# A change to a kernel

A Trainium2 kernel in Tile for eight cores. Each change is traced through the code before it is run; then its result is given, and at the end why.

## The inputs

From the reference program:

~~~python
kernel_name = 'mk_xattn_seq_d1_seqx_r4_64a91f'
~~~

The reference program's inputs, by name, type and shape, before any split over the cores:

~~~text
x: bfloat16 [16, 112, 320]
ctx_2048: bfloat16 [16, 375, 512]
fside_S_0: bfloat16 [112]
L0_xattn_W_q: bfloat16 [320, 320]
L0_xattn_W_k: bfloat16 [512, 320]
L0_xattn_W_v: bfloat16 [512, 320]
L0_xattn_W_k_ip: bfloat16 [512, 320]
L0_xattn_W_v_ip: bfloat16 [512, 320]
L0_xattn_W_out: bfloat16 [320, 320]
L0_xattn_b_out: bfloat16 [320]
~~~

## The kernel

This version passes the check below.

~~~python
from contextlib import ExitStack
from concourse import mybir
from concourse.libnrt import (
    PhysicalAddress,
    get_dma_mask_from_physical,
    logical_to_physical_core_id,
)
F32 = mybir.dt.float32
BF = mybir.dt.bfloat16
ACT = mybir.ActivationFunctionType
ALU = mybir.AluOpType
AX = mybir.AxisListType
ET = mybir.EngineType
S, C, E, H, DH, T, NIP = 112, 320, 512, 20, 16, 371, 4
TB = 124
NT = (124, 124, 123)
VW_ = 21
CH = 4
CW = CH * S
CS = (128, 128, 64)
LSC = 2.0 ** 20
GROUPS = [list(range(8))]
def input_shard_spec():
    b8 = ("core_a", "core_b", "hbm")
    return {"x": (b8, None, None), "ctx_2048": (b8, None, None)}
def kernel(tc, ins, outs):
    nc = tc.nc
    x, ctx, fside = ins["x"], ins["ctx_2048"], ins["fside_S_0"]
    W = {k: ins["L0_xattn_" + k] for k in ("W_q", "W_k", "W_v", "W_k_ip", "W_v_ip", "W_out", "b_out")}
    out = outs[0]
    PE, V, A, G, SP = nc.tensor, nc.vector, nc.scalar, nc.gpsimd, nc.sync
    with ExitStack() as st:
        sb = st.enter_context(tc.sbuf_pool(name="sb", bufs=1))
        ps_s = st.enter_context(tc.psum_pool(name="ps_s", bufs=2))
        ps_y = st.enter_context(tc.psum_pool(name="ps_y", bufs=3))
        ps_r = st.enter_context(tc.psum_pool(name="ps_r", bufs=1))
        def t(shape, dt, name):
            return sb.tile(shape, dt, name=name)
        def bank(kind, shape, dt=F32):
            return {"s": ps_s, "y": ps_y, "r": ps_r}[kind].tile(shape, dt, name=kind)
        cx = [t([TB, 3, E], BF, f"cx{b}") for b in range(2)]
        ip_sb = t([8, E], BF, "ip_sb")
        wk = t([128, 4, C], BF, "wk")
        wv = t([128, 4, C + 8], BF, "wv")
        wki = t([128, 4, C], BF, "wki")
        wvi = t([128, 4, C], BF, "wvi")
        wq = t([80, 4, C], BF, "wq")
        wo = t([128, 3, C], BF, "wo")
        x_sb = t([S, 2, C], BF, "x_sb")
        bb = t([1, C], BF, "bb")
        fs_b = t([S, 1], BF, "fs_b")
        fs = t([S, 1], F32, "fs")
        wz = t([128, 512], BF, "wz")
        ident = t([128, 128], BF, "ident")
        m8 = t([128, 8], F32, "m8")
        m2 = t([128, 2], F32, "m2")
        sel = t([128, CH, CH], BF, "sel")
        onr = t([1, S], BF, "onr")
        NPT, NPR = 4, 3
        PT = [t([TB, 3, CW + 16], BF, f"PT{i}") for i in range(NPT)]
        PR = [t([TB, 3, CW + 16], BF, f"PR{i}") for i in range(NPR)]
        kT = [t([128, 3, 3 * TB + 4], BF, f"kT{b}") for b in range(2)]
        qb = [t([128, 3, 2, S], BF, f"qb{b}") for b in range(2)]
        va = [t([TB, 3, H, VW_], BF, f"va{b}") for b in range(2)]
        gat = [t([S, 7, C], BF, f"gat{b}") for b in range(2)]
        cT = [t([128, 4, 3 * TB], BF, f"cT{b}") for b in range(2)]
        U = [[t([TB, 3 * TB], BF, f"U{b}{i}") for i in range(3)] for b in range(2)]
        xT = t([80, 4, 2 * S], BF, "xT")
        qT = t([128, 3, 2 * S], BF, "qT")
        ipn = t([8, E], BF, "ipn")
        sq = t([8, E], F32, "sq")
        n2 = t([8, 1], F32, "n2")
        ipT = t([128, 4, 8], BF, "ipT")
        bdk = t([128, 3, 2, 8, 4], BF, "bdk")
        bdv = t([128, 3, 2, 8, 4], BF, "bdv")
        nsv = t([S, 2, H], F32, "nsv")
        rs = [t([S, H, VW_], F32, f"rs{b}") for b in range(2)]
        ez = [t([S, H], F32, f"ez{b}") for b in range(2)]
        rz = [t([S, H], F32, f"rz{b}") for b in range(2)]
        at = [t([S, H, DH], BF, f"at{b}") for b in range(2)]
        aT = [t([128, 3, S], BF, f"aT{b}") for b in range(2)]
        aip = t([S, 2, 80], F32, "aip")
        VWt = [t([80, C], BF, f"VW{b}") for b in range(2)]
        osb = [t([S, C], BF, f"osb{b}") for b in range(2)]
        oview = out.rearrange("(r b) s c -> b s r c", b=2)
        def w512(w):
            return w[:, :].rearrange("(k p) c -> p k c", p=128)
        R = {}
        held = {}
        def setup():
            cv = [ctx[b, 0:372, :].rearrange("(p j) e -> p j e", j=3) for b in range(2)]
            A.preload_act_table_set("natural_log_exp_and_others")
            SP.dma_start(out=cx[0][:, 0, :], in_=cv[0][:, 0, :])
            SP.dma_start(out=cx[0][:, 1:3, :], in_=cv[0][:, 1:3, :])
            SP.dma_start(out=x_sb[:, 0, :], in_=x[0, :, :])
            SP.dma_start(out=wq[:], in_=W["W_q"][:, :].rearrange("(k p) c -> p k c", p=80))
            for b in range(2):
                SP.dma_start(out=ip_sb[4 * b:4 * b + 4, :], in_=ctx[b, 371:375, :])
            SP.dma_start(out=wk[:], in_=w512(W["W_k"]))
            SP.dma_start(out=x_sb[:, 1, :], in_=x[1, :, :])
            SP.dma_start(out=wv[:, :, 0:C], in_=w512(W["W_v"]))
            SP.dma_start(out=cx[1][:], in_=cv[1])
            SP.dma_start(out=wki[:], in_=w512(W["W_k_ip"]))
            SP.dma_start(out=wvi[:], in_=w512(W["W_v_ip"]))
            SP.dma_start(out=wo[:, 0:2, :], in_=W["W_out"][0:256, :].rearrange("(k p) c -> p k c", p=128))
            SP.dma_start(out=wo[0:64, 2, :], in_=W["W_out"][256:320, :])
            V.memset(wz[:], 0.0)
            pz = bank("y", [128, 512])
            for _ in range(4):
                PE.matmul(pz[:], lhsT=wz[:, 0:128], rhs=wz[:], start=True, stop=True)
            G.memset(ident[:], 1.0)
            G.affine_select(out=ident[:], in_=ident[:], pattern=[[-1, 128]], compare_op=ALU.is_equal,
                            fill=0.0, base=0, channel_multiplier=1)
            G.memset(m8[:], DH ** -0.5)
            G.affine_select(out=m8[:], in_=m8[:], pattern=[[-16, 8]], compare_op=ALU.is_ge,
                            fill=0.0, base=0, channel_multiplier=1)
            G.affine_select(out=m8[:], in_=m8[:], pattern=[[16, 8]], compare_op=ALU.is_ge,
                            fill=0.0, base=15, channel_multiplier=-1)
            V.tensor_reduce(out=m2[:], in_=m8[:].rearrange("p (k s) -> p s k", s=2), axis=AX.X, op=ALU.add)
            G.dma_start(out=fs_b[:], in_=fside[:].unsqueeze(1))
            G.dma_start(out=bb[:], in_=W["b_out"][:].unsqueeze(0))
            for p_ in PT + PR:
                G.memset(p_[:, :, CW:CW + 16], 0.0)
            for b in range(2):
                G.memset(va[b][:, :, :, 16:17], 1.0)
                G.memset(kT[b][:, :, 3 * TB:], 0.0)
            G.memset(sel[:], 0.0)
            G.memset(sel[:].rearrange("p a b -> p (a b)")[:, 0:CH * CH:CH + 1], 1.0)
            G.memset(onr[:], 1.0)
            G.memset(gat[0][:].bitcast(F32), 0.0)
            G.memset(gat[1][:].bitcast(F32), 0.0)
            held["cc"] = st.enter_context(tc.collective(replica_groups=GROUPS, shared_outs=[g[:] for g in gat], sems=2))
            G.tensor_copy(out=fs[:], in_=fs_b[:])
        def ctr_half(b, pc, half, js=(0, 1, 2)):
            for j in js:
                for k in (2 * half, 2 * half + 1):
                    PE.transpose(pc[half][:, k % 2, j * TB:(j + 1) * TB], cx[b][:, j, 128 * k:128 * (k + 1)], ident[0:TB, 0:TB])
        def cev(b, pc, half, eng):
            (V.tensor_copy if eng is V else A.copy)(out=cT[b][:, 2 * half:2 * half + 2, :], in_=pc[half][:])
        def xtrans(b, kind="y"):
            bs = slice(b * S, (b + 1) * S)
            px = bank(kind, [80, 4, S], BF)
            for k in range(4):
                PE.transpose(px[:, k, :], x_sb[:, b, 80 * k:80 * k + 80], ident[0:S, 0:S])
            V.tensor_copy(out=xT[:, :, bs], in_=px[:])
        def qproj(b, kind="y"):
            bs = slice(b * S, (b + 1) * S)
            pq = bank(kind, [128, 3, S])
            for i in range(3):
                for k in range(4):
                    PE.matmul(pq[0:CS[i], i, :], lhsT=wq[:, k, 128 * i:128 * i + CS[i]], rhs=xT[:, k, bs],
                              start=k == 0, stop=k == 3)
            A.copy(out=qT[:, 0:2, bs], in_=pq[:, 0:2, :])
            A.copy(out=qT[0:64, 2, bs], in_=pq[0:64, 2, :])
        def qblk(b, eng, i0, i1):
            bs = slice(b * S, (b + 1) * S)
            n, m = CS[i0], i1 - i0
            eng.tensor_tensor(out=qb[b][0:n, i0:i1], in0=qT[0:n, i0:i1, bs].unsqueeze(2).broadcast_to([n, m, 2, S]),
                              in1=m2[0:n, :].unsqueeze(1).unsqueeze(3).broadcast_to([n, m, 2, S]), op=ALU.mult)
        def kproj(b, i, kind="y"):
            pk = bank(kind, [128, 3 * TB])
            for k in range(4):
                PE.matmul(pk[0:CS[i]], lhsT=wk[:, k, 128 * i:128 * i + CS[i]], rhs=cT[b][:, k, :], start=k == 0, stop=k == 3)
            A.copy(out=kT[b][0:CS[i], i, 0:3 * TB], in_=pk[0:CS[i]])
        def gram(b, i, kind="y"):
            pg = held["pg", b, i] = bank(kind, [TB, 3 * TB])
            for k in range(4):
                PE.matmul(pg[:, i * TB:], lhsT=cT[b][:, k, i * TB:(i + 1) * TB], rhs=cT[b][:, k, i * TB:], start=k == 0, stop=k == 3)
        def gevac(b, i):
            pg = held["pg", b, i]
            V.tensor_copy(out=U[b][i][:, i * TB:(i + 1) * TB], in_=pg[:, i * TB:(i + 1) * TB])
            if i < 2:
                A.mul(out=U[b][i][:, (i + 1) * TB:], in_=pg[:, (i + 1) * TB:], mul=2.0)
        def gram_(b, i):
            gram(b, i)
            gevac(b, i)
        def vproj(b, j, kind="y"):
            pv = bank(kind, [TB, C + 8])
            for k in range(4):
                PE.matmul(pv[:], lhsT=cT[b][:, k, j * TB:(j + 1) * TB], rhs=wv[:, k, :], start=k == 0, stop=k == 3)
            A.copy(out=va[b][:, j, :, 0:16], in_=pv[:, 0:C].rearrange("p (h d) -> p h d", d=16))
            V.tensor_copy(out=va[b][:, j, :, 17:21], in_=pv[:, C + 4 * b:C + 4 * b + 4].unsqueeze(1).broadcast_to([TB, H, 4]))
        def ip_sq():
            A.activation(out=sq[:], in_=ip_sb[:], func=ACT.Square, accum_out=n2[:])
        def ip_ln():
            V.tensor_scalar(out=n2[:], in0=n2[:], scalar1=1e-24, scalar2=None, op0=ALU.max)
            A.activation(out=n2[:], in_=n2[:], func=ACT.Ln, scale=LSC)
            A.activation(out=n2[:], in_=n2[:], func=ACT.Exp, scale=-0.5)
        def ip_nrm():
            V.tensor_scalar(out=ipn[:], in0=ip_sb[:], scalar1=n2[:], scalar2=0.5 * LSC, op0=ALU.mult, op1=ALU.mult)
        def ip_trans(kind="y"):
            pt = bank(kind, [128, 8, 8], BF)
            for k in range(4):
                PE.transpose(pt[:, k, :], ip_sb[:, 128 * k:128 * (k + 1)], ident[0:8, 0:8])
                PE.transpose(pt[:, 4 + k, :], ipn[:, 128 * k:128 * (k + 1)], ident[0:8, 0:8])
            V.tensor_copy(out=wv[:, :, C:C + 8], in_=pt[:, 4:8, :])
            V.tensor_copy(out=ipT[:], in_=pt[:, 0:4, :])
        def ip_kv(wt, bd, kind="y"):
            pk = bank(kind, [128, 3, 2, 4])
            for i in range(3):
                for k in range(4):
                    PE.matmul(pk[0:CS[i], i], lhsT=wt[:, k, 128 * i:128 * i + CS[i]], rhs=ipT[:, k, :], start=k == 0, stop=k == 3)
            for i in range(3):
                n, nh = CS[i], CS[i] // 16
                V.tensor_tensor(out=bd[0:n, i, :, 0:nh, :], in0=pk[0:n, i].unsqueeze(2).broadcast_to([n, 2, nh, 4]),
                                in1=m8[0:n, 0:nh].unsqueeze(1).unsqueeze(3).broadcast_to([n, 2, nh, 4]), op=ALU.mult)
        def ip_score(b, kind="y"):
            pa = bank(kind, [S, 80])
            for i in range(3):
                n, nh = CS[i], CS[i] // 16
                PE.matmul(pa[:, 32 * i:32 * i + 4 * nh], lhsT=qT[0:n, i, b * S:(b + 1) * S], rhs=bdk[0:n, i, b, 0:nh, :], start=True, stop=True)
            V.tensor_copy(out=aip[:, b, :], in_=pa[:])
        def ip_vw(b, kind="y"):
            pw = bank(kind, [80, C])
            for i in range(3):
                n, nh = CS[i], CS[i] // 16
                PE.matmul(pw[32 * i:32 * i + 4 * nh, :], lhsT=bdv[0:n, i, b, 0:nh, :], rhs=wo[0:n, i, :], start=True, stop=True)
            A.mul(out=VWt[b][:], in_=pw[:], mul=DH ** 0.5)
        seq = [(b, c) for b in range(2) for c in range(5)]
        def score(ns, js):
            tiles = {n: bank("s", [128, 2, 512]) for n in ns}
            for j in js:
                o = (j - js[0]) * 2 * S
                for n in ns:
                    b, c = seq[n]
                    for p in range(2):
                        r = 64 * (c % 2) + 32 * p
                        PE.matmul(tiles[n][:, p, o:o + 2 * S], lhsT=kT[b][r:r + 32, c // 2, j * TB:j * TB + 128],
                                  rhs=qb[b][r:r + 32, c // 2, :, :], start=True, stop=True)
            for n in ns:
                for j in js:
                    o = (j - js[0]) * 2 * S
                    A.activation(out=PT[n % NPT][0:NT[j], j, 0:CW].rearrange("p (a f) -> p a f", a=2),
                                 in_=tiles[n][0:NT[j], :, o:o + 2 * S], func=ACT.Exp)
        def ymul(n, j, kind="y"):
            b, c = seq[n]
            P_, Q_ = PT[n % NPT], PR[n % NPR]
            y_ = bank(kind, [128, 512])
            for i2 in range(j + 1):
                PE.matmul(y_[0:NT[j], 0:CW], lhsT=U[b][i2][0:NT[i2], j * TB:j * TB + NT[j]],
                          rhs=P_[0:NT[i2], i2, 0:CW], start=i2 == 0, stop=i2 == j)
            V.tensor_tensor(out=Q_[0:NT[j], j, 0:CW], in0=y_[0:NT[j], 0:CW], in1=P_[0:NT[j], j, 0:CW], op=ALU.mult)
        def pv_(n):
            b, c = seq[n]
            for hh in range(CH):
                h = CH * c + hh
                for j in range(3):
                    PE.matmul(R[b][:, h * VW_:(h + 1) * VW_], lhsT=PT[n % NPT][0:NT[j], j, hh * S:hh * S + 128],
                              rhs=va[b][0:NT[j], j, h, :], start=j == 0, stop=j == 2)
        def presum(n):
            Q_ = PR[n % NPR]
            G.tensor_tensor(out=Q_[:, 0, 0:CW], in0=Q_[:, 0, 0:CW], in1=Q_[:, 1, 0:CW], op=ALU.add)
            G.tensor_tensor(out=Q_[0:NT[2], 0, 0:CW], in0=Q_[0:NT[2], 0, 0:CW], in1=Q_[0:NT[2], 2, 0:CW], op=ALU.add)
        def nsq(n, js, first=True, last=True):
            if first:
                held["q"] = bank("y", [128, CH])
            for j in js:
                for hh in range(CH):
                    PE.matmul(held["q"][:], lhsT=PR[n % NPR][0:NT[j], j, hh * S:hh * S + 128], rhs=sel[0:NT[j], hh, :],
                              start=first and j == js[0] and hh == 0, stop=last and j == js[-1] and hh == CH - 1)
        def nsq_out(n):
            b, c = seq[n]
            V.tensor_copy(out=nsv[:, b, CH * c:CH * c + CH], in_=held["q"][0:S, :])
        tl = [dict() for _ in range(2)]
        def tail_r(b, h0, h1):
            A.copy(out=rs[b][:, h0:h1], in_=R[b][0:S, h0 * VW_:h1 * VW_].rearrange("p (h w) -> p h w", w=VW_))
        def tail_ez(b, h0, h1):
            z = rs[b][:, h0:h1, 16]
            V.scalar_tensor_tensor(out=ez[b][:, h0:h1], in0=z, scalar=1e-24, in1=z, op0=ALU.mult, op1=ALU.mult)
        def tail_rz(b, h0, h1):
            V.reciprocal(out=rz[b][:, h0:h1], in_=rs[b][:, h0:h1, 16])
        def tail_a(b, h0, h1, eng):
            eng.tensor_tensor(out=at[b][:, h0:h1], in0=rs[b][:, h0:h1, 0:16],
                              in1=rz[b][:, h0:h1].unsqueeze(2).broadcast_to([S, h1 - h0, DH]), op=ALU.mult)
        def tail_w(b, h0, h1, src):
            d = tl[b]
            if "w" not in d:
                d["w"] = t([S, H], F32, f"w{b}")
            V.tensor_tensor(out=d["w"][:, h0:h1], in0=src, in1=ez[b][:, h0:h1], op=ALU.max)
        def tail_ln(b):
            w_ = tl[b]["w"]
            A.activation(out=w_[:], in_=w_[:], func=ACT.Ln, scale=LSC)
            A.activation(out=w_[:], in_=w_[:], func=ACT.Exp, scale=-0.5)
        def tail_at(b, i0, i1):
            pa = bank("y", [128, 3, S], BF)
            for i in range(i0, i1):
                PE.transpose(pa[0:CS[i], i, :], at[b][:, 8 * i:8 * i + CS[i] // 16, :], ident[0:S, 0:S])
            if i0 == 0:
                A.copy(out=aT[b][:, 0:2, :], in_=pa[:, 0:2, :])
            if i1 == 3:
                A.copy(out=aT[b][0:64, 2, :], in_=pa[0:64, 2, :])
        def tail_c1(b):
            d = tl[b]
            fu = d["fu"] = t([S, H, 4], F32, f"fu{b}")
            V.tensor_tensor(out=fu[:], in0=rs[b][:, :, 17:21], in1=d["w"][:].unsqueeze(2).broadcast_to([S, H, 4]), op=ALU.mult)
        def tail_c2(b):
            fu = tl[b]["fu"]
            V.tensor_tensor(out=fu[:], in0=fu[:], in1=aip[:, b, :].rearrange("p (h n) -> p h n", n=4), op=ALU.add)
        def tail_c3(b):
            d = tl[b]
            mx = d["mx"] = t([S, H], F32, f"mx{b}")
            V.tensor_reduce(out=mx[:], in_=d["fu"][:], axis=AX.X, op=ALU.max)
        def tail_c4(b):
            d = tl[b]
            fu = d["fu"]
            V.tensor_tensor(out=fu[:], in0=fu[:], in1=d["mx"][:].unsqueeze(2).broadcast_to([S, H, 4]), op=ALU.subtract)
        def tail_ex(b):
            fu = tl[b]["fu"]
            A.activation(out=fu[:], in_=fu[:], func=ACT.Exp)
        def tail_d1(b):
            d = tl[b]
            sm = d["sm"] = t([S, H], F32, f"sm{b}")
            V.tensor_reduce(out=sm[:], in_=d["fu"][:], axis=AX.X, op=ALU.add)
        def tail_d2(b):
            sm = tl[b]["sm"]
            V.reciprocal(out=sm[:], in_=sm[:])
        def tail_d3(b):
            d = tl[b]
            pb = d["pb"] = t([S, H, 4], BF, f"pb{b}")
            V.scalar_tensor_tensor(out=pb[:], in0=d["fu"][:], scalar=fs[:], in1=d["sm"][:].unsqueeze(2).broadcast_to([S, H, 4]),
                                   op0=ALU.mult, op1=ALU.mult)
        def tail_pt(b, kind="y"):
            d = tl[b]
            pp = bank(kind, [80, S], BF)
            PE.transpose(pp[:], d["pb"][:], ident[0:S, 0:S])
            pbT = d["pbT"] = t([80, S], BF, f"pbT{b}")
            V.tensor_copy(out=pbT[:], in_=pp[:])
        def tail_o(b):
            po = tl[b]["po"] = bank("s", [S, C])
            PE.matmul(po[:], lhsT=ident[0:S, 0:S], rhs=x_sb[:, b, :], start=True, stop=False)
            PE.matmul(po[:], lhsT=onr[:], rhs=bb[:], start=False, stop=False)
        def tail_oa(b, i0, i1):
            for i in range(i0, i1):
                PE.matmul(tl[b]["po"][:], lhsT=aT[b][0:CS[i], i, :], rhs=wo[0:CS[i], i, :], start=False, stop=False)
        def tail_e(b):
            d = tl[b]
            po = d["po"]
            PE.matmul(po[:], lhsT=d["pbT"][:], rhs=VWt[b][:], start=False, stop=True)
            if b == 0:
                A.copy(out=osb[b][:], in_=po[:])
            else:
                V.tensor_copy(out=osb[b][:], in_=po[:])
        def send(b):
            cc = held["cc"]
            recv = cc.sems[b]
            for arm in tc.SwitchCoreId([ET.Pool]):
                base = arm.logical - arm.logical % 8
                rank = arm.logical % 8
                phys = [logical_to_physical_core_id(base + r, arm.node_id_4, trn_type="TRN2") for r in range(8)]
                assert phys[rank] == arm.pa.phys
                if rank == 0:
                    cc.wait_entry_barrier(synchronizes=[gat[b][:]])
                    n = sum(bin(get_dma_mask_from_physical(phys[r], phys[0])).count("1") for r in range(1, 8))
                    cc.wait_inc(recv, n, acquire=[gat[b][:]])
                else:
                    pa = PhysicalAddress.from_phys(phys[0], node_id=arm.node_id_4)
                    cc.remote_dma(gat[b][:, rank - 1, :], osb[b][:], remote_sem=recv, pid=pa.pnc, routing_id=pa.rid,
                                  dma_engine_mask=get_dma_mask_from_physical(phys[rank], phys[0]))
            SP.dma_start(out=oview[b][:, 0, :], in_=osb[b][:])
            SP.dma_start(out=oview[b][:, 1:8, :], in_=gat[b][:])
        with tc.manual_schedule(engines={ET.PE, ET.DVE, ET.Activation, ET.Pool, ET.SP}):
            setup()
            pt = bank("s", [128, 2, 1024], BF)
            pc0 = [pt[:, h_, 0:6 * TB].rearrange("p (k f) -> p k f", k=2) for h_ in range(2)]
            ctr_half(0, pc0, 0, (0,))
            ctr_half(0, pc0, 1, (0,))
            ctr_half(0, pc0, 0, (1, 2))
            cev(0, pc0, 0, V)
            ctr_half(0, pc0, 1, (1, 2))
            cev(0, pc0, 1, A)
            ip_sq()
            xtrans(0)
            gram(0, 0)
            qproj(0)
            ip_ln()
            qblk(0, V, 0, 2)
            kproj(0, 0, "r")
            gevac(0, 0)
            ip_nrm()
            gram(0, 1)
            gram(0, 2)
            xtrans(1)
            gevac(0, 1)
            gevac(0, 2)
            qproj(1)
            score((0, 1), (0, 1))
            qblk(0, V, 2, 3)
            ip_trans()
            qblk(1, G, 0, 2)
            qblk(1, G, 2, 3)
            vproj(0, 0, "r")
            vproj(0, 1)
            vproj(0, 2)
            score((0, 1), (2,))
            def f_ct1(half):
                if half == 0:
                    held["pc"] = [bank("y", [128, 2, 3 * TB], BF) for i in range(2)]
                ctr_half(1, held["pc"], half)
                cev(1, held["pc"], half, (V, A)[half])
            fill = {
                (0, 0): lambda: kproj(0, 1),
                (0, 2): lambda: f_ct1(0),
                (0, 3): lambda: f_ct1(1),
                (1, 0): lambda: score((2, 3), (0, 1)),
                (1, 1): lambda: kproj(0, 2),
                (1, 2): lambda: kproj(1, 0),
                (1, 3): lambda: score((2, 3), (2,)),
                (2, 0): lambda: gram_(1, 0),
                (2, 2): lambda: gram_(1, 1),
                (3, 0): lambda: (score((4,), (0, 1)), score((4,), (2,))),
                (3, 1): lambda: gram_(1, 2),
                (3, 2): lambda: vproj(1, 0),
                (4, 0): lambda: score((5, 6), (0, 1)),
                (4, 1): lambda: vproj(1, 1),
                (4, 2): lambda: vproj(1, 2),
                (4, 3): lambda: (tail_r(0, 0, 20), score((5, 6), (2,))),
                (5, 0): lambda: kproj(1, 1),
                (5, 1): lambda: (tail_ez(0, 0, 20), tail_rz(0, 0, 20), tail_a(0, 0, 20, G)),
                (5, 2): lambda: ip_kv(wki, bdk),
                (5, 3): lambda: ip_score(0),
                (6, 0): lambda: (tail_w(0, 0, 20, nsv[:, 0, :]), score((7, 8), (0, 1))),
                (6, 1): lambda: (tail_ln(0), kproj(1, 2)),
                (6, 2): lambda: (tail_c1(0), ip_kv(wvi, bdv)),
                (6, 3): lambda: (tail_c2(0), score((7, 8), (2,))),
                (7, 0): lambda: (tail_c3(0), ip_score(1)),
                (7, 1): lambda: tail_c4(0),
                (7, 2): lambda: (tail_at(0, 0, 3), tail_ex(0)),
                (7, 3): lambda: tail_d1(0),
                (8, 0): lambda: (score((9,), (0, 1)), score((9,), (2,)), tail_d2(0)),
                (8, 1): lambda: tail_d3(0),
                (8, 2): lambda: ip_vw(0),
                (8, 3): lambda: (tail_pt(0), tail_r(1, 0, 16)),
            }
            for n in range(9):
                def slot(k):
                    if (n, k) in fill:
                        fill[n, k]()
                if n % 5 == 0:
                    R[n // 5] = bank("r", [128, 512])
                ymul(n, 0)
                slot(0)
                ymul(n, 1)
                slot(1)
                pv_(n)
                slot(2)
                ymul(n, 2)
                if n > 0:
                    nsq(n - 1, (0,))
                    nsq_out(n - 1)
                presum(n)
                slot(3)
            ymul(9, 0)
            tail_ez(1, 0, 16)
            tail_rz(1, 0, 16)
            tail_a(1, 0, 16, G)
            ymul(9, 1)
            tail_o(1)
            ymul(9, 2)
            pv_(9)
            tail_r(1, 16, 20)
            nsq(8, (0,))
            nsq_out(8)
            tail_w(1, 0, 16, nsv[:, 1, 0:16])
            tail_at(1, 0, 2)
            nsq(9, (0, 1), last=False)
            nsq(9, (2,), first=False)
            tail_ez(1, 16, 20)
            tail_w(1, 16, 20, held["q"][0:S, :])
            tail_ln(1)
            ip_vw(1)
            tail_rz(1, 16, 20)
            tail_a(1, 16, 20, V)
            tail_oa(1, 0, 2)
            tail_at(1, 2, 3)
            tail_c1(1)
            tail_c2(1)
            tail_c3(1)
            tail_c4(1)
            tail_ex(1)
            tail_o(0)
            tail_oa(0, 0, 3)
            tail_e(0)
            send(0)
            tail_oa(1, 2, 3)
            tail_d1(1)
            tail_d2(1)
            tail_d3(1)
            tail_pt(1)
            tail_e(1)
            send(1)
~~~

## The check

Each version is built for the chip and then run in the instruction-level simulator with its race detector on. The run must end, and the outputs must be finite and agree with the reference within bounds. A version can fail by a data race, a semaphore race, a deadlock, NaN or inf, wrong values, a read of memory that it has not written, or a refusal by the build. The simulator fills memory that was never written with NaN and refuses most reads of bytes that still belong to an earlier tile. Tile gives a tile its slot at its first write; tiles of one tag take their slots in the order in which the code first writes them, while other ready work may be reordered; a deadlock over slots is found when the kernel is built.

## Change 1, to the kernel above

~~~diff
--- before.py
+++ after.py
@@ -32,12 +32,11 @@
     with ExitStack() as st:
         sb = st.enter_context(tc.sbuf_pool(name="sb", bufs=1))
         ps_s = st.enter_context(tc.psum_pool(name="ps_s", bufs=2))
-        ps_y = st.enter_context(tc.psum_pool(name="ps_y", bufs=3))
-        ps_r = st.enter_context(tc.psum_pool(name="ps_r", bufs=1))
+        ps_y = st.enter_context(tc.psum_pool(name="ps_y", bufs=4))
         def t(shape, dt, name):
             return sb.tile(shape, dt, name=name)
         def bank(kind, shape, dt=F32):
-            return {"s": ps_s, "y": ps_y, "r": ps_r}[kind].tile(shape, dt, name=kind)
+            return {"s": ps_s, "y": ps_y}[kind].tile(shape, dt, name=kind)
         cx = [t([TB, 3, E], BF, f"cx{b}") for b in range(2)]
         ip_sb = t([8, E], BF, "ip_sb")
         wk = t([128, 4, C], BF, "wk")
@@ -73,8 +72,9 @@
         ipT = t([128, 4, 8], BF, "ipT")
         bdk = t([128, 3, 2, 8, 4], BF, "bdk")
         bdv = t([128, 3, 2, 8, 4], BF, "bdv")
-        nsv = t([S, 2, H], F32, "nsv")
-        rs = [t([S, H, VW_], F32, f"rs{b}") for b in range(2)]
+        RW = CH * VW_ + CH
+        rs = t([S, 10, RW], F32, "rs")
+        w = [t([S, H], F32, f"w{b}") for b in range(2)]
         ez = [t([S, H], F32, f"ez{b}") for b in range(2)]
         rz = [t([S, H], F32, f"rz{b}") for b in range(2)]
         at = [t([S, H, DH], BF, f"at{b}") for b in range(2)]
@@ -158,7 +158,7 @@
             eng.tensor_tensor(out=qb[b][0:n, i0:i1], in0=qT[0:n, i0:i1, bs].unsqueeze(2).broadcast_to([n, m, 2, S]),
                               in1=m2[0:n, :].unsqueeze(1).unsqueeze(3).broadcast_to([n, m, 2, S]), op=ALU.mult)
         def kproj(b, i, kind="y"):
-            pk = bank(kind, [128, 3 * TB])
+            pk = bank(kind, [128, 420])[:, 0:3 * TB]
             for k in range(4):
                 PE.matmul(pk[0:CS[i]], lhsT=wk[:, k, 128 * i:128 * i + CS[i]], rhs=cT[b][:, k, :], start=k == 0, stop=k == 3)
             A.copy(out=kT[b][0:CS[i], i, 0:3 * TB], in_=pk[0:CS[i]])
@@ -240,47 +240,46 @@
                 PE.matmul(y_[0:NT[j], 0:CW], lhsT=U[b][i2][0:NT[i2], j * TB:j * TB + NT[j]],
                           rhs=P_[0:NT[i2], i2, 0:CW], start=i2 == 0, stop=i2 == j)
             V.tensor_tensor(out=Q_[0:NT[j], j, 0:CW], in0=y_[0:NT[j], 0:CW], in1=P_[0:NT[j], j, 0:CW], op=ALU.mult)
-        def pv_(n):
+        def pv_nsq(n):
             b, c = seq[n]
+            r = bank("y", [128, RW])
             for hh in range(CH):
-                h = CH * c + hh
                 for j in range(3):
-                    PE.matmul(R[b][:, h * VW_:(h + 1) * VW_], lhsT=PT[n % NPT][0:NT[j], j, hh * S:hh * S + 128],
-                              rhs=va[b][0:NT[j], j, h, :], start=j == 0, stop=j == 2)
+                    PE.matmul(r[:, hh * VW_:(hh + 1) * VW_], lhsT=PT[n % NPT][0:NT[j], j, hh * S:hh * S + 128],
+                              rhs=va[b][0:NT[j], j, CH * c + hh, :], start=j == 0, stop=j == 2)
+            if n > 0:
+                nsq(r[:, CH * VW_:], n - 1, (0,))
+            m = RW if n > 0 else CH * VW_
+            A.copy(out=rs[:, n, 0:m], in_=r[0:S, 0:m])
         def presum(n):
             Q_ = PR[n % NPR]
             G.tensor_tensor(out=Q_[:, 0, 0:CW], in0=Q_[:, 0, 0:CW], in1=Q_[:, 1, 0:CW], op=ALU.add)
             G.tensor_tensor(out=Q_[0:NT[2], 0, 0:CW], in0=Q_[0:NT[2], 0, 0:CW], in1=Q_[0:NT[2], 2, 0:CW], op=ALU.add)
-        def nsq(n, js, first=True, last=True):
-            if first:
-                held["q"] = bank("y", [128, CH])
+        def nsq(q, n, js, first=True, last=True):
             for j in js:
                 for hh in range(CH):
-                    PE.matmul(held["q"][:], lhsT=PR[n % NPR][0:NT[j], j, hh * S:hh * S + 128], rhs=sel[0:NT[j], hh, :],
+                    PE.matmul(q, lhsT=PR[n % NPR][0:NT[j], j, hh * S:hh * S + 128], rhs=sel[0:NT[j], hh, :],
                               start=first and j == js[0] and hh == 0, stop=last and j == js[-1] and hh == CH - 1)
-        def nsq_out(n):
-            b, c = seq[n]
-            V.tensor_copy(out=nsv[:, b, CH * c:CH * c + CH], in_=held["q"][0:S, :])
         tl = [dict() for _ in range(2)]
-        def tail_r(b, h0, h1):
-            A.copy(out=rs[b][:, h0:h1], in_=R[b][0:S, h0 * VW_:h1 * VW_].rearrange("p (h w) -> p h w", w=VW_))
-        def tail_ez(b, h0, h1):
-            z = rs[b][:, h0:h1, 16]
-            V.scalar_tensor_tensor(out=ez[b][:, h0:h1], in0=z, scalar=1e-24, in1=z, op0=ALU.mult, op1=ALU.mult)
-        def tail_rz(b, h0, h1):
-            V.reciprocal(out=rz[b][:, h0:h1], in_=rs[b][:, h0:h1, 16])
-        def tail_a(b, h0, h1, eng):
-            eng.tensor_tensor(out=at[b][:, h0:h1], in0=rs[b][:, h0:h1, 0:16],
-                              in1=rz[b][:, h0:h1].unsqueeze(2).broadcast_to([S, h1 - h0, DH]), op=ALU.mult)
-        def tail_w(b, h0, h1, src):
-            d = tl[b]
-            if "w" not in d:
-                d["w"] = t([S, H], F32, f"w{b}")
-            V.tensor_tensor(out=d["w"][:, h0:h1], in0=src, in1=ez[b][:, h0:h1], op=ALU.max)
+        def rv(b, c0, c1):
+            return rs[:, 5 * b + c0:5 * b + c1, 0:CH * VW_].rearrange("p c (h w) -> p c h w", w=VW_)
+        def hv(x_, c0, c1):
+            return x_[:, CH * c0:CH * c1].rearrange("p (c h) -> p c h", h=CH)
+        def tail_ez(b, c0, c1):
+            z = rv(b, c0, c1)[:, :, :, 16]
+            V.scalar_tensor_tensor(out=hv(ez[b], c0, c1), in0=z, scalar=1e-24, in1=z, op0=ALU.mult, op1=ALU.mult)
+        def tail_rz(b, c0, c1):
+            V.reciprocal(out=hv(rz[b], c0, c1), in_=rv(b, c0, c1)[:, :, :, 16])
+        def tail_a(b, c0, c1, eng):
+            eng.tensor_tensor(out=at[b][:, CH * c0:CH * c1, :].rearrange("p (c h) d -> p c h d", h=CH), in0=rv(b, c0, c1)[:, :, :, 0:16],
+                              in1=hv(rz[b], c0, c1).unsqueeze(3).broadcast_to([S, c1 - c0, CH, DH]), op=ALU.mult)
+        def tail_w(b, c0, c1, src=None):
+            if src is None:
+                src = rs[:, 5 * b + c0 + 1:5 * b + c1 + 1, CH * VW_:]
+            V.tensor_tensor(out=hv(w[b], c0, c1), in0=src, in1=hv(ez[b], c0, c1), op=ALU.max)
         def tail_ln(b):
-            w_ = tl[b]["w"]
-            A.activation(out=w_[:], in_=w_[:], func=ACT.Ln, scale=LSC)
-            A.activation(out=w_[:], in_=w_[:], func=ACT.Exp, scale=-0.5)
+            A.activation(out=w[b][:], in_=w[b][:], func=ACT.Ln, scale=LSC)
+            A.activation(out=w[b][:], in_=w[b][:], func=ACT.Exp, scale=-0.5)
         def tail_at(b, i0, i1):
             pa = bank("y", [128, 3, S], BF)
             for i in range(i0, i1):
@@ -292,7 +291,8 @@
         def tail_c1(b):
             d = tl[b]
             fu = d["fu"] = t([S, H, 4], F32, f"fu{b}")
-            V.tensor_tensor(out=fu[:], in0=rs[b][:, :, 17:21], in1=d["w"][:].unsqueeze(2).broadcast_to([S, H, 4]), op=ALU.mult)
+            V.tensor_tensor(out=fu[:].rearrange("p (c h) n -> p c h n", h=CH), in0=rv(b, 0, 5)[:, :, :, 17:21],
+                            in1=hv(w[b], 0, 5).unsqueeze(3).broadcast_to([S, 5, CH, 4]), op=ALU.mult)
         def tail_c2(b):
             fu = tl[b]["fu"]
             V.tensor_tensor(out=fu[:], in0=fu[:], in1=aip[:, b, :].rearrange("p (h n) -> p h n", n=4), op=ALU.add)
@@ -360,8 +360,7 @@
             SP.dma_start(out=oview[b][:, 1:8, :], in_=gat[b][:])
         with tc.manual_schedule(engines={ET.PE, ET.DVE, ET.Activation, ET.Pool, ET.SP}):
             setup()
-            pt = bank("s", [128, 2, 1024], BF)
-            pc0 = [pt[:, h_, 0:6 * TB].rearrange("p (k f) -> p k f", k=2) for h_ in range(2)]
+            pc0 = [bank("s", [128, 2, 3 * TB], BF) for _ in range(2)]
             ctr_half(0, pc0, 0, (0,))
             ctr_half(0, pc0, 1, (0,))
             ctr_half(0, pc0, 0, (1, 2))
@@ -372,23 +371,23 @@
             xtrans(0)
             gram(0, 0)
             qproj(0)
+            gevac(0, 0)
             ip_ln()
             qblk(0, V, 0, 2)
-            kproj(0, 0, "r")
-            gevac(0, 0)
+            kproj(0, 0)
             ip_nrm()
             gram(0, 1)
             gram(0, 2)
-            xtrans(1)
             gevac(0, 1)
             gevac(0, 2)
+            xtrans(1)
+            score((0, 1), (0, 1))
+            ip_trans()
+            qblk(0, V, 2, 3)
             qproj(1)
-            score((0, 1), (0, 1))
-            qblk(0, V, 2, 3)
-            ip_trans()
             qblk(1, G, 0, 2)
             qblk(1, G, 2, 3)
-            vproj(0, 0, "r")
+            vproj(0, 0)
             vproj(0, 1)
             vproj(0, 2)
             score((0, 1), (2,))
@@ -413,12 +412,12 @@
                 (4, 0): lambda: score((5, 6), (0, 1)),
                 (4, 1): lambda: vproj(1, 1),
                 (4, 2): lambda: vproj(1, 2),
-                (4, 3): lambda: (tail_r(0, 0, 20), score((5, 6), (2,))),
+                (4, 3): lambda: (score((5, 6), (2,))),
                 (5, 0): lambda: kproj(1, 1),
-                (5, 1): lambda: (tail_ez(0, 0, 20), tail_rz(0, 0, 20), tail_a(0, 0, 20, G)),
+                (5, 1): lambda: (tail_ez(0, 0, 5), tail_rz(0, 0, 5), tail_a(0, 0, 5, G)),
                 (5, 2): lambda: ip_kv(wki, bdk),
                 (5, 3): lambda: ip_score(0),
-                (6, 0): lambda: (tail_w(0, 0, 20, nsv[:, 0, :]), score((7, 8), (0, 1))),
+                (6, 0): lambda: (tail_w(0, 0, 5), score((7, 8), (0, 1))),
                 (6, 1): lambda: (tail_ln(0), kproj(1, 2)),
                 (6, 2): lambda: (tail_c1(0), ip_kv(wvi, bdv)),
                 (6, 3): lambda: (tail_c2(0), score((7, 8), (2,))),
@@ -429,47 +428,44 @@
                 (8, 0): lambda: (score((9,), (0, 1)), score((9,), (2,)), tail_d2(0)),
                 (8, 1): lambda: tail_d3(0),
                 (8, 2): lambda: ip_vw(0),
-                (8, 3): lambda: (tail_pt(0), tail_r(1, 0, 16)),
+                (8, 3): lambda: (tail_pt(0)),
             }
             for n in range(9):
                 def slot(k):
                     if (n, k) in fill:
                         fill[n, k]()
-                if n % 5 == 0:
-                    R[n // 5] = bank("r", [128, 512])
                 ymul(n, 0)
                 slot(0)
                 ymul(n, 1)
                 slot(1)
-                pv_(n)
+                ymul(n, 2)
                 slot(2)
-                ymul(n, 2)
-                if n > 0:
-                    nsq(n - 1, (0,))
-                    nsq_out(n - 1)
+                pv_nsq(n)
                 presum(n)
                 slot(3)
             ymul(9, 0)
-            tail_ez(1, 0, 16)
-            tail_rz(1, 0, 16)
-            tail_a(1, 0, 16, G)
+            tail_o(0)
+            tail_oa(0, 0, 3)
+            tail_ez(1, 0, 4)
+            tail_rz(1, 0, 4)
+            tail_a(1, 0, 4, G)
             ymul(9, 1)
+            tail_e(0)
+            send(0)
             tail_o(1)
             ymul(9, 2)
-            pv_(9)
-            tail_r(1, 16, 20)
-            nsq(8, (0,))
-            nsq_out(8)
-            tail_w(1, 0, 16, nsv[:, 1, 0:16])
+            ip_vw(1)
+            pv_nsq(9)
+            q9 = bank("y", [128, CH])
+            nsq(q9[:], 9, (0, 1), last=False)
+            tail_w(1, 0, 4)
+            tail_ez(1, 4, 5)
+            nsq(q9[:], 9, (2,), first=False)
+            tail_w(1, 4, 5, q9[0:S, :].unsqueeze(1))
+            tail_ln(1)
             tail_at(1, 0, 2)
-            nsq(9, (0, 1), last=False)
-            nsq(9, (2,), first=False)
-            tail_ez(1, 16, 20)
-            tail_w(1, 16, 20, held["q"][0:S, :])
-            tail_ln(1)
-            ip_vw(1)
-            tail_rz(1, 16, 20)
-            tail_a(1, 16, 20, V)
+            tail_rz(1, 4, 5)
+            tail_a(1, 4, 5, V)
             tail_oa(1, 0, 2)
             tail_at(1, 2, 3)
             tail_c1(1)
@@ -477,10 +473,6 @@
             tail_c3(1)
             tail_c4(1)
             tail_ex(1)
-            tail_o(0)
-            tail_oa(0, 0, 3)
-            tail_e(0)
-            send(0)
             tail_oa(1, 2, 3)
             tail_d1(1)
             tail_d2(1)
~~~

### Trace

**Step 1. The diff, hunk by hunk.**
- Pools: `ps_r` goes and `ps_y` takes 4 bufs. `bank` loses kind "r".
- Tiles: `nsv` and the two `rs{b}` go. One `rs` of [112, 10, 88] F32 arrives, and `w` becomes two up-front tiles.
- `kproj`: allocates [128, 420] and uses columns 0:372.
- `pv_` becomes `pv_nsq`, a "y" tile [128, 88] per chunk holding four 21-column groups plus four nsq columns. One ScalarE copy evacuates it.
- `nsq` takes its target AP. `nsq_out` and `tail_r` go.
- `tail_ez`, `tail_rz`, `tail_a`, `tail_w`, `tail_ln` and `tail_c1` index by chunk through `rv` and `hv`.
- `pc0`: two "s" tiles replace one.
- Prologue: `gevac(0, 0)`, `xtrans(1)`, `ip_trans` and `qproj(1)` move. The "r" kinds go.
- Loop: `ymul(n, 2)` precedes `pv_nsq(n)`, and `R` is no longer filled.
- Epilogue: output and send of batch 0 move up, `ip_vw(1)` moves up, and `q9` is a separate "y" tile.

**Step 2. PSUM space.** An "s" slot is 2×512×4 = 4096 B, two banks, and two slots make 4. The largest "y" tile is 512×4 = 2048 B, and four slots make 4. The total is 8 of 8. The 420-column tile is 1680 B, one bank. Each `pc0` tile is 2×372×2 = 1488 B, so each transpose output stays in one bank. Its rows start at multiples of 744 B and its runs hold 124 two-byte elements, so every pair is an aligned word, as the Trainium skill's PSUM page requires for transposes.

**Step 3. SBUF space.** Removed: 160 + 2×1680 = 3520 B per partition. Added: 10×88×4 = 3520 B. `w0` and `w1` existed before, made inside `tail_w`. Growth is nil apart from padding.

**Step 4. Can the "y" slots lock?** Take strict rotation, the harshest case: tile k needs tile k−4 finished by instructions written earlier. Prologue order of first writes: 1 `pz`, 2 px0, 3 pg00, 4 pq0, 5 kproj(0,0), 6 pg01, 7 pg02, 8 px1, 9 ip_trans, 10 pq1, 11 to 13 vproj.
- Tile 7 needs pg00. Its last readers are in `gevac(0, 0)`, now written directly after `qproj(0)`, so they precede it.
- Tile 8 needs pq0, copied inside `qproj`.
- Tiles 10 and 11 need pg01 and pg02. Both `gevac` calls precede `xtrans(1)`.

Trip n = 0: y(0,0), kproj(0,1), y(0,1), y(0,2), pc[0], r, pc[1]. Although `held["pc"]` names both tiles before r, pc[1] gets its slot only at its first write in slot 3, and each is evacuated at once. Middle trip n = 4: ymul, vproj, ymul, vproj, r; each is read in the function that writes it. At the end `q9` stays live until `tail_w(1, 4, 5, ...)`, with no "y" allocation between. No slot wait points forward.

**Step 5. The "s" slots.** The `pc0` tiles are read by both `cev` calls before `score((0, 1), (0, 1))`. Every `score` call evacuates its own tiles. po0 runs from `tail_o(0)` to `tail_e(0)`, before `tail_o(1)` takes another. At most two are live.

**Step 6. Does the nsq group spoil the pv groups in one bank?** The first nsq matmul has start set, which clears bits over the whole bank. The Trainium skill's PSUM page says that only bits are cleared, never data, and that matmuls complete in program order. All four pv groups are complete by then, since j = 2 of hh = 3 is issued earlier, and nothing accumulates into columns 0:84 afterwards. The nsq matmuls all address columns 84:88: hh = 0 overwrites and hh = 1..3 add. `q9` has its own bank, and its second call passes `first=False`, so no second clear occurs.

**Step 7. Which row holds which norm?** `nsq(r[:, CH * VW_:], n - 1, (0,))` puts chunk n−1's norms into `rs[:, n, 84:88]`. `tail_w(0, 0, 5)` reads rows 1:6, which are chunks 0 to 4. Row 5 is written in trip 5 and the read is in slot (6,0). `tail_w(1, 0, 4)` reads rows 6:10, chunks 5 to 8, after `pv_nsq(9)`. Chunk 9 comes from `q9`. Row 0's columns 84:88 are never written; could they be read? `m` is 84 for n = 0, `tail_w` starts at row 1, and `rv` stops at column 84. No reader touches them.

**Step 8. Reads of the other columns.** `tail_ez(0, 0, 5)` in slot (5,1) reads rows 0:5, the last written in trip 4. `tail_ez(1, 0, 4)` after `ymul(9, 0)` reads rows 5:9, written through trip 8. `tail_ez(1, 4, 5)` follows `pv_nsq(9)`. `tail_c1(1)` reads rows 5:10 and all of `w[1]`, both tail_w pieces being earlier.

**Step 9. Shapes and operand ranks.** `rv(b, 0, 5)` has free steps 88, 21, 1 and shape [112, 5, 4, 21]. `tail_a` yields three free dims on GpSimd and VectorE. `qblk` already gives both engines three free dims with non-mergeable steps, so the encoding takes them. The output `at` splits 20 heads as 5×4, and the order 4c+h matches the old h. `q9[0:S, :].unsqueeze(1)` is [112, 1, 4], against `hv(w[1], 4, 5)` of the same shape, with only one PSUM input. GpSimd reads `rs` and `rz`, both SBUF.

**Step 10. PT and PR lifetimes.** `score((5, 6), ...)` in slot (4,0) overwrites PT[1] and PT[2], last used in trips 1 and 2. `score((7, 8), ...)` in (6,0) overwrites PT[3] and PT[0], used in trips 3 and 4. `score((9,), ...)` takes PT[1] from n = 5. `nsq(n-1)` follows `presum(n-1)` and reads PR[(n−1)%3], while trip n writes PR[n%3]. Lhs slices end at 336+128 = 464, inside the zeroed pad.

**Step 11. Prologue moves.** The first score uses kT and qb chunk 0, made by `kproj(0, 0)` and `qblk(0, V, 0, 2)`. Chunk 2 of qb is built later and first read by n = 4. `ip_trans` follows `ip_nrm` and precedes every `vproj`, so `wv[:, :, C:C + 8]` is written. `qproj(1)` follows `xtrans(1)`, and `qblk(1, ...)` follows it.

**Step 12. Earlier `send(0)`.** `tail_e(0)` needs pbT0 from (8,3), VWt[0] from (8,2) and aT[0] from (7,2), all earlier. Does rank 0's wait on Pool block work that a peer needs? Pool's last compute, `tail_a(1, 0, 4, G)`, is written before `send(0)`. After it only `send(1)` uses Pool and SP, since `tail_a(1, 4, 5, V)` is on VectorE. Each batch keeps its own `cc.sems[b]` and `gat[b]`, in the same order. The collective's internals are not printed, and their use is unchanged.

**Step 13. Leftover names.** No printed line reads `nsv`, `R[...]`, `held["q"]`, `tl[b]["w"]` or kind "r" any more. The parameter `w` in `w512` only shadows the list locally.

**Step 14. Weighing.** No fault was found. The riskiest new access is `tail_w` reading norms shifted by one row, beside the unwritten corner of row 0; `src = rs[:, 5 * b + c0 + 1:5 * b + c1 + 1, CH * VW_:]` closes it. The next risk, the shared bank, is closed by the serial order of groups in `pv_nsq`. The forecast is a pass, with remaining doubt in builder checks on the new access patterns.

Verdict before the run: it passes the check (chance of passing: 88 in 100).

### Result

The version passed the check.

## Why change 1 passed

A near version was refused by the build:

~~~text
ValueError: Not enough space for pool "ps_r" with 4 kb per partition, max_allocated=0 in MemoryType.PSUM. There was 1 banks left
Pool allocated at kernel.py:44
~~~

From that version to this one (the hunks that bear on the fault; 6 others are left out):

~~~diff
--- before.py
+++ after.py
@@ -33,10 +33,9 @@
         sb = st.enter_context(tc.sbuf_pool(name="sb", bufs=1))
         ps_s = st.enter_context(tc.psum_pool(name="ps_s", bufs=2))
-        ps_y = st.enter_context(tc.psum_pool(name="ps_y", bufs=3))
-        ps_r = st.enter_context(tc.psum_pool(name="ps_r", bufs=1))
+        ps_y = st.enter_context(tc.psum_pool(name="ps_y", bufs=4))
         def t(shape, dt, name):
             return sb.tile(shape, dt, name=name)
         def bank(kind, shape, dt=F32):
-            return {"s": ps_s, "y": ps_y, "r": ps_r}[kind].tile(shape, dt, name=kind)
+            return {"s": ps_s, "y": ps_y}[kind].tile(shape, dt, name=kind)
         cx = [t([TB, 3, E], BF, f"cx{b}") for b in range(2)]
         ip_sb = t([8, E], BF, "ip_sb")
@@ -240,41 +241,44 @@
                           rhs=P_[0:NT[i2], i2, 0:CW], start=i2 == 0, stop=i2 == j)
             V.tensor_tensor(out=Q_[0:NT[j], j, 0:CW], in0=y_[0:NT[j], 0:CW], in1=P_[0:NT[j], j, 0:CW], op=ALU.mult)
-        def pv_(n):
+        def pv_nsq(n):
             b, c = seq[n]
+            r = bank("y", [128, RW])
             for hh in range(CH):
-                h = CH * c + hh
                 for j in range(3):
-                    PE.matmul(R[b][:, h * VW_:(h + 1) * VW_], lhsT=PT[n % NPT][0:NT[j], j, hh * S:hh * S + 128],
-                              rhs=va[b][0:NT[j], j, h, :], start=j == 0, stop=j == 2)
+                    PE.matmul(r[:, hh * VW_:(hh + 1) * VW_], lhsT=PT[n % NPT][0:NT[j], j, hh * S:hh * S + 128],
+                              rhs=va[b][0:NT[j], j, CH * c + hh, :], start=j == 0, stop=j == 2)
+            if n > 0:
+                nsq(r[:, CH * VW_:], n - 1, (0,))
+            m = RW if n > 0 else CH * VW_
+            A.copy(out=rs[:, n, 0:m], in_=r[0:S, 0:m])
         def presum(n):
             Q_ = PR[n % NPR]
             G.tensor_tensor(out=Q_[:, 0, 0:CW], in0=Q_[:, 0, 0:CW], in1=Q_[:, 1, 0:CW], op=ALU.add)
             G.tensor_tensor(out=Q_[0:NT[2], 0, 0:CW], in0=Q_[0:NT[2], 0, 0:CW], in1=Q_[0:NT[2], 2, 0:CW], op=ALU.add)
-        def nsq(n, js, first=True, last=True):
-            b, c = seq[n]
+        def nsq(q, n, js, first=True, last=True):
             for j in js:
                 for hh in range(CH):
-                    PE.matmul(Q[:, b, CH * c:CH * c + CH], lhsT=PR[n % NPR][0:NT[j], j, hh * S:hh * S + 128], rhs=sel[0:NT[j], hh, :],
+                    PE.matmul(q, lhsT=PR[n % NPR][0:NT[j], j, hh * S:hh * S + 128], rhs=sel[0:NT[j], hh, :],
                               start=first and j == js[0] and hh == 0, stop=last and j == js[-1] and hh == CH - 1)
         tl = [dict() for _ in range(2)]
-        def tail_r(b, h0, h1):
-            A.copy(out=rs[b][:, h0:h1], in_=R[b][0:S, h0 * VW_:h1 * VW_].rearrange("p (h w) -> p h w", w=VW_))
-        def tail_ez(b, h0, h1):
-            z = rs[b][:, h0:h1, 16]
-            V.scalar_tensor_tensor(out=ez[b][:, h0:h1], in0=z, scalar=1e-24, in1=z, op0=ALU.mult, op1=ALU.mult)
-        def tail_rz(b, h0, h1):
-            V.reciprocal(out=rz[b][:, h0:h1], in_=rs[b][:, h0:h1, 16])
-        def tail_a(b, h0, h1, eng):
-            eng.tensor_tensor(out=at[b][:, h0:h1], in0=rs[b][:, h0:h1, 0:16],
-                              in1=rz[b][:, h0:h1].unsqueeze(2).broadcast_to([S, h1 - h0, DH]), op=ALU.mult)
-        def tail_w(b, h0, h1):
-            d = tl[b]
-            if "w" not in d:
-                d["w"] = t([S, H], F32, f"w{b}")
-            V.tensor_tensor(out=d["w"][:, h0:h1], in0=Q[0:S, b, h0:h1], in1=ez[b][:, h0:h1], op=ALU.max)
+        def rv(b, c0, c1):
+            return rs[:, 5 * b + c0:5 * b + c1, 0:CH * VW_].rearrange("p c (h w) -> p c h w", w=VW_)
+        def hv(x_, c0, c1):
+            return x_[:, CH * c0:CH * c1].rearrange("p (c h) -> p c h", h=CH)
+        def tail_ez(b, c0, c1):
+            z = rv(b, c0, c1)[:, :, :, 16]
+            V.scalar_tensor_tensor(out=hv(ez[b], c0, c1), in0=z, scalar=1e-24, in1=z, op0=ALU.mult, op1=ALU.mult)
+        def tail_rz(b, c0, c1):
+            V.reciprocal(out=hv(rz[b], c0, c1), in_=rv(b, c0, c1)[:, :, :, 16])
+        def tail_a(b, c0, c1, eng):
+            eng.tensor_tensor(out=at[b][:, CH * c0:CH * c1, :].rearrange("p (c h) d -> p c h d", h=CH), in0=rv(b, c0, c1)[:, :, :, 0:16],
+                              in1=hv(rz[b], c0, c1).unsqueeze(3).broadcast_to([S, c1 - c0, CH, DH]), op=ALU.mult)
+        def tail_w(b, c0, c1, src=None):
+            if src is None:
+                src = rs[:, 5 * b + c0 + 1:5 * b + c1 + 1, CH * VW_:]
+            V.tensor_tensor(out=hv(w[b], c0, c1), in0=src, in1=hv(ez[b], c0, c1), op=ALU.max)
         def tail_ln(b):
-            w_ = tl[b]["w"]
-            A.activation(out=w_[:], in_=w_[:], func=ACT.Ln, scale=LSC)
-            A.activation(out=w_[:], in_=w_[:], func=ACT.Exp, scale=-0.5)
+            A.activation(out=w[b][:], in_=w[b][:], func=ACT.Ln, scale=LSC)
+            A.activation(out=w[b][:], in_=w[b][:], func=ACT.Exp, scale=-0.5)
         def tail_at(b, i0, i1):
             pa = bank("y", [128, 3, S], BF)
@@ -370,5 +375,5 @@
             ip_ln()
             qblk(0, V, 0, 2)
-            kproj(0, 0, "r")
+            kproj(0, 0)
             ip_nrm()
             gram(0, 1)
@@ -387,5 +392,4 @@
             vproj(0, 2)
             score((0, 1), (2,))
-            Q = ps_r.tile([128, 2, H], F32, name="q")
             def f_ct1(half):
                 if half == 0:
@@ -431,15 +435,11 @@
                     if (n, k) in fill:
                         fill[n, k]()
-                if n % 5 == 0:
-                    R[n // 5] = bank("r", [128, 420])
                 ymul(n, 0)
                 slot(0)
                 ymul(n, 1)
                 slot(1)
-                pv_(n)
+                ymul(n, 2)
                 slot(2)
-                ymul(n, 2)
-                if n > 0:
-                    nsq(n - 1, (0,))
+                pv_nsq(n)
                 presum(n)
                 slot(3)
~~~

The place most exposed was PSUM space. Two "s" slots of 2×512×4 = 4096 B take four banks, and four "y" slots of at most 2048 B take the other four, so 8 of 8 are used.

The near version kept `bufs=3` for `ps_y` and put two names in `ps_r`: `bank("r", [128, 420])` (1680 B) and `Q = ps_r.tile([128, 2, H], F32, name="q")` (160 B). Each pads to one bank, so `ps_r` asked for two banks, the message's "4 kb per partition". With 4 + 3 taken, "There was 1 banks left".

The rule is padding to whole banks per tag within eight banks: the PSUM page gives the eight banks, the message the refusal. Here `ps_y` has `bufs=4` and no third pool exists. `r = bank("y", [128, RW])` carries both the pv columns and the norm columns.

Sharing the bank stays correct because the pv groups run one after another, and `nsq(r[:, CH * VW_:], n - 1, (0,))` starts only after the last. Its `start` clears written-bits, not data, and columns 0:84 receive no later add. Row 0's unwritten columns 84:88 are never read, since `src` starts at row `5 * b + c0 + 1`.

The trace in hindsight. The forecast was right. Step 2 decided it, counting 4 + 4 = 8 banks; the same count gives 4 + 3 + 2 = 9 for the near version, which was refused. Step 6 closed the bank sharing and step 7 the shifted norm rows. Three details are false, and none changes the verdict. Step 1 lists `tail_ln` among the functions that index through `rv` and `hv`, but it takes `w[b][:]` whole. Step 4's list for trip n = 4 leaves out a `ymul`: the "y" tiles are ymul, ymul, vproj, ymul, vproj, r, each still read in the function that writes it. Step 12's question places rank 0's count wait on Pool, where `cc.wait_inc` does not put it.

The pass settles step 14's doubt about builder checks on the new patterns. Step 12 left the collective's internals open and closed on unchanged use. The settled rule is that `cc.wait_inc` on a semaphore of `cc.sems` without `block_collective` itself holds no engine; later accesses to `gat[b]` wait, here the SP store of it. Moving `send(0)` earlier therefore cannot stall Pool through that wait. Behaviour on a chip: not run.

To carry over. When PSUM accumulators are merged or moved between pools, count banks as the sum over pools of each tag's padded size times bufs, against eight. Then check that groups now sharing a bank and quadrant, each with its own `start`, run one after another, because each `start` clears the written-bits of that bank on the quadrants it writes.
